# A change to a kernel

A Trainium2 kernel in Tile for eight cores. Each change is traced through the code before it is run; then its result is given, and at the end why.

## The inputs

From the reference program:

~~~python
kernel_name = 'mk_xattn_ffn_d1_seqx_r4_265d83'
~~~

The reference program's inputs, by name, type and shape, before any split over the cores:

~~~text
x: bfloat16 [16, 128, 256]
ctx_1024: bfloat16 [16, 128, 256]
L0_xattn_igate_kernel: bfloat16 [768, 8]
L0_xattn_igate_bias: bfloat16 [8]
L0_xattn_fgate_kernel: bfloat16 [768, 8]
L0_xattn_fgate_bias: bfloat16 [8]
L0_ffn_switch_w: bfloat16 [256, 8]
L0_ffn_switch_b: bfloat16 [8]
L0_ffn_w1: bfloat16 [8, 256, 1024]
L0_ffn_b1: bfloat16 [8, 1024]
L0_ffn_w2: bfloat16 [8, 1024, 256]
L0_ffn_b2: bfloat16 [8, 256]
~~~

## The kernel

This version passes the check below.

~~~python
import math
from concourse import mybir
from concourse.libnrt import CoreAddress, get_dma_mask_from_physical, logical_to_physical_core_id
A = mybir.AluOpType
AF = mybir.ActivationFunctionType
AX = mybir.AxisListType
F32 = mybir.dt.float32
BF = mybir.dt.bfloat16
U32 = mybir.dt.uint32
I16 = mybir.dt.int16
I32 = mybir.dt.int32
EN = mybir.EngineType
NEG = -1.0e30
def input_shard_spec():
    m = ("core_a", "core_b", "hbm")
    return {"x": (m, None, None), "ctx_1024": (m, None, None)}
def kernel(tc, ins, outs):
    nc = tc.nc
    with (
        tc.sbuf_pool(name="const", bufs=1) as cp,
        tc.sbuf_pool(name="work", bufs=2) as wp,
        tc.psum_pool(name="psT", bufs=2) as ppT,
        tc.psum_pool(name="psL", bufs=4) as ppL,
        tc.psum_pool(name="psQ", bufs=2) as ppQ,
        tc.manual_schedule(engines={EN.PE, EN.Activation, EN.DVE, EN.Pool, EN.SP}),
    ):
        body(tc, nc, ins, outs[0], cp, wp, {"T": ppT, "L": ppL, "Q": ppQ})
def body(tc, nc, ins, out, cp, wp, pools):
    V, S_, G_, P_ = nc.vector, nc.scalar, nc.gpsimd, nc.tensor
    cnt = [0]
    def sb(shape, dt, name):
        return cp.tile(shape, dt, name=name)
    def wk(shape, dt, name, b):
        return wp.tile(shape, dt, name=f"{name}{b}", tag=name)
    def ps(shape, dt, tag):
        cnt[0] += 1
        return pools[tag].tile(shape, dt, tag=tag, name=f"ps{cnt[0]}")
    S_.preload_act_table_set("natural_log_exp_and_others")
    xt = sb([128, 2, 256], BF, "xt")
    ct = sb([128, 2, 256], BF, "ct")
    wg = sb([128, 2, 6, 32], BF, "wg")
    gbr = sb([2, 2, 32], BF, "gbr")
    swb = sb([128, 2, 8], BF, "swb")
    sbb = sb([1, 8], BF, "sbb")
    b1r = sb([64, 128], BF, "b1r")
    b2t = sb([8, 256], BF, "b2t")
    w1t = sb([128, 8, 2, 1024], BF, "w1t")
    w2t = sb([128, 8, 8, 256], BF, "w2t")
    def load(o, i):
        nc.sync.dma_start(out=o, in_=i)
    def load_w1(e):
        load(w1t[:, e], ins["L0_ffn_w1"][e].rearrange("(k p) f -> p k f", p=128))
    def load_w2(e, f0=0, f1=8):
        load(w2t[:, e, f0:f1], ins["L0_ffn_w2"][e].rearrange("(k p) d -> p k d", p=128)[:, f0:f1])
    ones = sb([128, 128], BF, "ones")
    zb = sb([128, 256], BF, "zb")
    onesf = sb([128, 128], F32, "onesf")
    eps5 = sb([128, 1], F32, "eps5")
    kz = sb([128, 4, 2, 2, 128], BF, "kz")
    vext = sb([128, 2, 8, 41], BF, "vext")
    every = [sb([128, 8, 256], BF, f"every{b}") for b in range(2)]
    V.memset(ones[:], 1.0)
    V.memset(zb[:], 0.0)
    NM = sb([128, 128], BF, "NM")
    V.memset(NM[64:128, :], 0.0)
    V.memset(wg[:], 0.0)
    V.memset(gbr[:], 0.0)
    V.memset(onesf[:], 1.0)
    V.memset(eps5[:], 1e-5)
    V.memset(vext[:, :, :, 32:33], 1.0)
    V.memset(kz[:].bitcast(U32), 0)
    load(xt[:], ins["x"].rearrange("b p d -> p b d"))
    load(ct[:], ins["ctx_1024"].rearrange("b p d -> p b d"))
    load(wg[:, 0, :, 0:8], ins["L0_xattn_igate_kernel"].rearrange("(k p) h -> p k h", p=128))
    load(wg[:, 1, :, 0:8], ins["L0_xattn_fgate_kernel"].rearrange("(k p) h -> p k h", p=128))
    load_w1(0)
    for g, nm in enumerate(("L0_xattn_igate_bias", "L0_xattn_fgate_bias")):
        load(gbr[g : g + 1, :, 0:8], ins[nm].rearrange("(o h) -> o h", o=1).unsqueeze(1).to_broadcast([1, 2, 8]))
    load(swb[:], ins["L0_ffn_switch_w"].rearrange("(k p) e -> p k e", p=128))
    load_w2(0)
    load(sbb[:], ins["L0_ffn_switch_b"].rearrange("(o e) -> o e", o=1))
    load_w1(1)
    load(b1r[:], ins["L0_ffn_b1"].rearrange("e (k f) -> (e k) f", f=128))
    load(b2t[:], ins["L0_ffn_b2"][:, :])
    load_w2(1)
    for e in range(2, 6):
        load_w1(e)
        load_w2(e)
    load_w1(6)
    load_w1(7)
    load_w2(6)
    for f in (0, 2, 4, 6):
        load_w2(7, f, f + 2)
    ident = sb([128, 128], BF, "ident")
    G_.affine_select(out=ident[:], in_=ones[:], pattern=[[-1, 128]], compare_op=A.is_equal, fill=0.0, base=0, channel_multiplier=1)
    maskneg = sb([128, 128], BF, "maskneg")
    G_.affine_select(out=maskneg[:], in_=zb[:, 0:128], pattern=[[1, 128]], compare_op=A.is_ge, fill=NEG, base=0, channel_multiplier=-1)
    gsel = sb([2, 2, 128], BF, "gsel")
    G_.affine_select(out=gsel[:], in_=ones[0:2, :].unsqueeze(1).to_broadcast([2, 2, 128]), pattern=[[-1, 2], [0, 128]], compare_op=A.is_equal, fill=0.0, base=0, channel_multiplier=1)
    hmask = sb([128, 4], BF, "hmask")
    G_.affine_select(out=hmask[:], in_=ones[:, 0:4], pattern=[[-32, 4]], compare_op=A.is_ge, fill=0.0, base=0, channel_multiplier=1)
    G_.affine_select(out=hmask[:], in_=hmask[:], pattern=[[32, 4]], compare_op=A.is_ge, fill=0.0, base=31, channel_multiplier=-1)
    ident_f = sb([128, 128], F32, "ident_f")
    G_.affine_select(out=ident_f[:], in_=onesf[:], pattern=[[-1, 128]], compare_op=A.is_equal, fill=0.0, base=0, channel_multiplier=1)
    tri = sb([128, 128], BF, "tri")
    G_.affine_select(out=tri[:], in_=ones[:], pattern=[[1, 128]], compare_op=A.is_ge, fill=0.0, base=0, channel_multiplier=-1)
    iota = sb([128, 512], I16, "iota")
    iota8 = sb([128, 8], F32, "iota8")
    sel2 = sb([128, 64], BF, "sel2")
    xn = sb([128, 2, 256], BF, "xn")
    st = sb([128, 2, 6], F32, "st")
    mv = sb([128, 2, 2], F32, "mv")
    rs1 = sb([128, 2], F32, "rs1")
    xT = sb([128, 2, 2, 128], BF, "xT")
    kT = sb([128, 2, 2, 128], BF, "kT")
    qT = sb([128, 2, 2, 128], BF, "qT")
    px = ps([128, 2, 2, 128], F32, "T")
    pk = ps([128, 2, 2, 128], BF, "T")
    gp = ps([64, 2, 128], F32, "L")
    pl = [ps([128, 4, 128], F32, "L") for _ in range(3)]
    mneg4 = maskneg[:].unsqueeze(1).to_broadcast([128, 4, 128])
    def warm(n, t):
        for _ in range(n):
            P_.matmul(t, lhsT=zb[:, 0:128], rhs=zb[:], start=True, stop=True)
    def prefill(i):
        P_.matmul(pl[i][:], lhsT=ident[:], rhs=mneg4, start=True, stop=False)
    warm(8, pl[0][:, 0:2, :])
    for b in range(2):
        for k in range(2):
            P_.matmul(px[:, b, k, :], lhsT=xt[:, b, k * 128 : (k + 1) * 128], rhs=ident[:], start=True, stop=True)
    for b in range(2):
        for k in range(2):
            P_.transpose(pk[:, b, k, :], ct[:, b, k * 128 : (k + 1) * 128], ident[:])
    warm(2, pl[0][:, 0:2, :])
    P_.matmul(gp[:], lhsT=zb[0:1, 0:64], rhs=zb[0:1, :], start=True, stop=False)
    for b in range(2):
        V.bn_stats(st[:, b, :], xt[:, b, :])
    for b in range(2):
        V.bn_aggr(mv[:, b, :], st[:, b, :])
    S_.activation(rs1[:], mv[:, :, 1], AF.Ln, bias=eps5[:])
    S_.activation(rs1[:], rs1[:], AF.Exp, scale=-0.5)
    S_.copy(xT[:], px[:])
    V.tensor_copy(kT[:], pk[:])
    for b in range(2):
        V.tensor_scalar(out=xn[:, b, :], in0=xt[:, b, :], scalar1=mv[:, b, 0:1], scalar2=rs1[:, b : b + 1], op0=A.subtract, op1=A.mult)
    V.tensor_copy(kz[96:128, 3], kT[96:128])
    G_.tensor_copy(kz[0:32, 0], kT[0:32])
    G_.tensor_copy(kz[32:64, 1], kT[32:64])
    S_.copy(kz[64:96, 2], kT[64:96])
    pq = [ps([128, 2, 128], BF, "T") for _ in range(2)]
    def gate(g, kb, src, last=False):
        for b in range(2):
            P_.matmul(gp[32 * b : 32 * b + 32, g, :], lhsT=wg[:, g, kb, :], rhs=src[:, b, kb % 2, :], start=False, stop=last)
    for kb in (2, 4):
        for g in (1, 0):
            gate(g, kb, kT)
    for b in range(2):
        for k in range(2):
            P_.transpose(pq[b][:, k, :], xn[:, b, k * 128 : (k + 1) * 128], ident[:])
    V.tensor_copy(qT[:, 0], pq[0][:])
    S_.copy(qT[:, 1], pq[1][:])
    for kb in (3, 5):
        for g in (1, 0):
            gate(g, kb, kT)
    P_.matmul(gp[:], lhsT=gbr[:].rearrange("p a b -> p (a b)"), rhs=gsel[:].rearrange("p a b -> p (a b)"), start=False, stop=False)
    for g in (1, 0):
        for kb in (0, 1):
            gate(g, kb, qT, last=(g == 0 and kb == 1))
    V.tensor_tensor(sel2[:], ident[:, 0:64], ident[:, 64:128], op=A.add)
    az = sb([64, 128], F32, "az")
    mz = sb([64, 128], F32, "mz")
    S_.activation(az[:], gp[:, 1, :], AF.Abs)
    S_.activation(az[:], az[:], AF.Exp, scale=-1.0)
    S_.activation(az[:], az[:], AF.Ln, bias=1.0)
    V.tensor_scalar(out=mz[:], in0=gp[:, 1, :], scalar1=0.0, scalar2=None, op0=A.min)
    wbd = sb([128, 2, 4, 8], BF, "wbd")
    for k in range(2):
        G_.tensor_tensor(wbd[:, k], swb[:, k, :].unsqueeze(1).to_broadcast([128, 4, 8]), hmask[:].unsqueeze(2).to_broadcast([128, 4, 8]), op=A.mult)
    for b in range(2):
        G_.tensor_copy(vext[:, b, :, 0:32], ct[:, b, :].rearrange("p (h d) -> p h d", d=32))
    qks = sb([128, 4, 4, 128], BF, "qks")
    pqk = []
    def qk(b, half):
        t = ps([128, 4, 128], F32, "Q")
        pqk.append(t)
        for h in range(4):
            P_.matmul(t[:, h, :], lhsT=kz[:, h, b, half, :], rhs=qT[:, b, half, :], start=True, stop=True)
    def qkev(i):
        S_.activation(qks[:, i], pqk[i][:], AF.Copy, scale=1.0 / math.sqrt(32.0))
    qk(0, 0)
    qk(0, 1)
    prefill(0)
    prefill(1)
    prefill(2)
    pv = ps([128, 5, 32], F32, "T")
    for b in range(2):
        for k in range(2):
            P_.matmul(pv[:, 2 * b + k, :], lhsT=kT[:, b, k, :], rhs=wbd[:, k].rearrange("p a b -> p (a b)"), start=True, stop=True)
    pw = pv[:, 4, :].rearrange("p (a e) -> p a e", e=8)
    for b in range(2):
        for k in range(2):
            P_.matmul(pw[:, b, :], lhsT=xT[:, b, k, :], rhs=swb[:, k, :], start=(k == 0), stop=(k == 1))
    for k in range(2):
        P_.matmul(pw[:, 2, :], lhsT=ones[:], rhs=swb[:, k, :], start=(k == 0), stop=(k == 1))
    P_.matmul(pw[:, 3, :], lhsT=ones[0:1, :], rhs=sbb[:], start=True, stop=True)
    xw = sb([128, 4, 8], F32, "xw")
    qkev(0)
    qkev(1)
    qk(1, 0)
    qk(1, 1)
    cs = sb([64, 128], F32, "cs")
    g = sb([64, 128], F32, "g")
    M = sb([64, 128], F32, "M")
    Gt = sb([128, 128], BF, "Gt")
    cm = sb([64, 128], F32, "cm")
    V.tensor_tensor_scan(cs[:], mz[:], az[:], 0.0, op0=A.add, op1=A.subtract)
    V.tensor_tensor(g[:], gp[:, 0, :], cs[:], op=A.subtract)
    S_.copy(Gt[0:64, :], g[:])
    qkev(2)
    qkev(3)
    V.tensor_tensor_scan(M[:], g[:], g[:], -3.0e38, op0=A.max, op1=A.max)
    V.tensor_scalar(out=NM[0:64, :], in0=M[:], scalar1=-1.0, scalar2=None, op0=A.mult)
    V.tensor_tensor(Gt[64:128, :], g[:], Gt[0:64, :], op=A.subtract)
    V.tensor_tensor(cm[:], NM[0:64, :], cs[:], op=A.subtract)
    V.tensor_copy(vext[:, :, :, 33:41], pv[:, 0:4, :].rearrange("p (b k) (h e) -> p b (k h) e", b=2, e=8))
    V.tensor_copy(xw[:], pw)
    CT = [wk([128, 8, 128], BF, "CT", b) for b in range(2)]
    E = sb([128, 64], F32, "E")
    D = {}
    def logd(b, half):
        t = pl[2 * b + half]
        h0 = 32 * b + 4 * half
        for h in range(4):
            P_.matmul(t[:, h, :], lhsT=ident[:, h0 + h : h0 + h + 1].to_broadcast([128, 128]), rhs=NM[:], start=False, stop=False)
        P_.matmul(t[:], lhsT=Gt[:], rhs=sel2[:, h0 : h0 + 4].unsqueeze(2).to_broadcast([128, 4, 128]), start=False, stop=True)
    def expd(b, half):
        D[b, half] = wk([128, 4, 128], BF, "D", f"{b}{half}")
        S_.activation(D[b, half][:], pl[2 * b + half][:], AF.Exp)
    def cmul(b, half):
        V.tensor_tensor(CT[b][:, 4 * half : 4 * half + 4, :], qks[:, 2 * b + half], D[b, half][:], op=A.mult)
    pn = [None, None]
    def num(b):
        pn[b] = ps([128, 8, 41], F32, "T")
        for h in range(8):
            P_.matmul(pn[b][:, h, :], lhsT=CT[b][:, h, :], rhs=vext[:, b, h, :], start=True, stop=True)
    G_.iota(iota[:], pattern=[[1024, 8], [1, 64]], base=1, channel_multiplier=0)
    G_.iota(iota8[:], pattern=[[1, 8]], base=0, channel_multiplier=0, allow_small_or_imprecise_dtypes=True)
    for b in range(2):
        G_.memset(every[b][:].bitcast(U32), 0)
    x1 = sb([128, 2, 256], BF, "x1")
    xn2 = sb([128, 2, 256], BF, "xn2")
    sq, ss, n1, vv, hn, mv2, st2, rs2, nb2, tp, tr = ({} for _ in range(11))
    lg, m8, i8, nm, ix, p1, pc = ({} for _ in range(7))
    oh = sb([128, 2, 8], BF, "oh")
    S = sb([128, 2, 512], BF, "S")
    es = sb([128, 2], F32, "es")
    prob = sb([128, 2], F32, "prob")
    phl = sb([128, 2, 2], BF, "phl")
    ohp = sb([128, 2, 8], BF, "ohp")
    pslot = sb([128, 4], F32, "pslot")
    def norm_1(b):
        n1[b] = wk([128, 8], F32, "n1", b)
        V.scalar_tensor_tensor(out=n1[b][:], in0=pn[b][:, :, 32], scalar=1e-6, in1=E[:, 32 * b : 32 * b + 8], op0=A.subtract, op1=A.max, reverse0=True)
    def norm_2(b):
        V.scalar_tensor_tensor(out=n1[b][:], in0=pn[b][:, :, 32], scalar=1e-6, in1=n1[b][:], op0=A.add, op1=A.max)
    def norm_3(b):
        V.scalar_tensor_tensor(out=n1[b][:], in0=n1[b][:], scalar=1e-6, in1=n1[b][:], op0=A.mult, op1=A.mult)
    def square(b):
        sq[b] = wk([128, 8, 32], F32, "sq", b)
        S_.activation(sq[b][:], pn[b][:, :, 0:32], AF.Square)
    def norm_4(b):
        ss[b] = wk([128, 8], F32, "ss", b)
        V.tensor_reduce(ss[b][:], sq[b][:], axis=AX.X, op=A.add)
    def norm_5(b):
        vv[b] = wk([128, 8], F32, "vv", b)
        V.scalar_tensor_tensor(out=vv[b][:], in0=ss[b][:], scalar=1.0 / 32.0, in1=n1[b][:], op0=A.mult, op1=A.add)
        S_.activation(vv[b][:], vv[b][:], AF.Ln)
        S_.activation(vv[b][:], vv[b][:], AF.Exp, scale=-0.5)
    def res_a(b):
        hn[b] = wk([128, 8, 32], BF, "hn", b)
        V.tensor_tensor(hn[b][:], pn[b][:, :, 0:32], vv[b][:].unsqueeze(2).to_broadcast([128, 8, 32]), op=A.mult)
    def res_b(b, eng):
        eng.tensor_tensor(x1[:, b, :], hn[b][:].rearrange("p h d -> p (h d)"), xt[:, b, :], op=A.add)
    def stat_1(b):
        st2[b] = wk([128, 6], F32, "st2", b)
        V.bn_stats(st2[b][:], x1[:, b, :])
    def stat_2(b):
        mv2[b] = wk([128, 2], F32, "mv2", b)
        V.bn_aggr(mv2[b][:], st2[b][:])
        rs2[b] = wk([128, 1], F32, "rs2", b)
        S_.activation(rs2[b][:], mv2[b][:, 1:2], AF.Ln, bias=eps5[:])
        S_.activation(rs2[b][:], rs2[b][:], AF.Exp, scale=-0.5)
    def rout_1(b):
        tp[b] = wk([128, 8, 8], F32, "tp", b)
        V.tensor_tensor(tp[b][:], pn[b][:, :, 33:41], vv[b][:].unsqueeze(2).to_broadcast([128, 8, 8]), op=A.mult)
    def rout_2(b):
        tr[b] = wk([128, 8], F32, "tr", b)
        V.tensor_reduce(tr[b][:], tp[b][:].rearrange("p h e -> p e h"), axis=AX.X, op=A.add)
    def rout_3(b):
        V.tensor_tensor(tr[b][:], tr[b][:], xw[:, b, :], op=A.add)
    def rout_4(b):
        V.scalar_tensor_tensor(out=tr[b][:], in0=xw[:, 2, :], scalar=mv2[b][:, 0:1], in1=tr[b][:], op0=A.mult, op1=A.subtract, reverse1=True)
    def rout_5(b):
        lg[b] = wk([128, 8], F32, "lg", b)
        V.scalar_tensor_tensor(out=lg[b][:], in0=tr[b][:], scalar=rs2[b][:], in1=xw[:, 3, :], op0=A.mult, op1=A.add)
    def rout_6(b):
        m8[b] = wk([128, 8], F32, "m8", b)
        V.max(m8[b][:], lg[b][:])
    def rout_7(b):
        i8[b] = wk([128, 8], U32, "i8", b)
        V.max_index(i8[b][:], m8[b][:], lg[b][:])
    def rout_8(b):
        V.tensor_scalar(out=oh[:, b, :], in0=iota8[:], scalar1=i8[b][:, 0:1], scalar2=None, op0=A.is_equal)
    def pool_a(b):
        nm[b] = wk([128, 1], F32, "nm", b)
        G_.tensor_scalar(out=nm[b][:], in0=m8[b][:, 0:1], scalar1=-1.0, scalar2=0.0, op0=A.mult, op1=A.add)
    def slot_0(b):
        ix[b] = wk([128, 1], F32, "ix", b)
        V.tensor_scalar(out=ix[b][:], in0=i8[b][:, 0:1], scalar1=1024.0, scalar2=None, op0=A.mult)
    def pexp(b):
        ex = wk([128, 8], F32, "ex", b)
        S_.activation(ex[:], lg[b][:], AF.Exp, bias=nm[b][:], accum_out=es[:, b : b + 1])
    def nbias(b):
        nb2[b] = wk([128, 1], F32, "nb2", b)
        V.tensor_scalar(out=nb2[b][:], in0=mv2[b][:, 0:1], scalar1=rs2[b][:], scalar2=-1.0, op0=A.mult, op1=A.mult)
    def xnorm(b):
        S_.activation(xn2[:, b, :], x1[:, b, :], AF.Identity, bias=nb2[b][:], scale=rs2[b][:])
    def rank(b):
        pc[b] = ps([128, 8], F32, "L")
        for j in range(b):
            P_.matmul(pc[b][:], lhsT=ones[:], rhs=oh[:, j, :], start=(j == 0), stop=False)
        P_.matmul(pc[b][:], lhsT=tri[:], rhs=oh[:, b, :], start=(b == 0), stop=True)
    def slot_1(b):
        p1[b] = wk([128, 1], F32, "p1", b)
        jk = wk([128, 8], F32, "jk", b)
        V.scalar_tensor_tensor(out=jk[:], in0=pc[b][:], scalar=1.0, in1=oh[:, b, :], op0=A.mult, op1=A.mult, accum_out=p1[b][:])
    def slot_2(b):
        V.tensor_scalar(out=S[:, b, :], in0=iota[:], scalar1=ix[b][:], scalar2=p1[b][:], op0=A.subtract, op1=A.is_equal)
    pl.append(ps([128, 4, 128], F32, "L"))
    warm(3, pl[3][:, 0:2, :])
    prefill(3)
    logd(0, 0)
    expd(0, 0)
    logd(0, 1)
    expd(0, 1)
    cmul(0, 0)
    pe = ps([128, 64], F32, "T")
    P_.transpose(pe[:], cm[:], ident_f[0:64, 0:64])
    S_.activation(E[:], pe[:], AF.Exp)
    logd(1, 0)
    expd(1, 0)
    logd(1, 1)
    cmul(0, 1)
    num(0)
    expd(1, 1)
    cmul(1, 0)
    V.tensor_scalar(out=E[:], in0=E[:], scalar1=1e18, scalar2=1e-6, op0=A.min, op1=A.add)
    cmul(1, 1)
    num(1)
    dm = ps([128, 4, 128], F32, "L")
    warm(48, dm[:, 0:2, :])
    square(0)
    square(1)
    norm_1(0)
    norm_4(0)
    norm_2(0)
    norm_1(1)
    norm_3(0)
    norm_2(1)
    norm_5(0)
    norm_4(1)
    norm_3(1)
    res_a(0)
    norm_5(1)
    res_b(0, G_)
    rout_1(0)
    rout_2(0)
    res_a(1)
    rout_3(0)
    rout_1(1)
    res_b(1, V)
    stat_1(0)
    rout_2(1)
    stat_2(0)
    stat_1(1)
    stat_2(1)
    rout_3(1)
    rout_4(0)
    rout_5(0)
    nbias(0)
    xnorm(0)
    rout_6(0)
    rout_4(1)
    rout_5(1)
    nbias(1)
    xnorm(1)
    rout_6(1)
    rout_7(0)
    pool_a(0)
    pexp(0)
    rout_7(1)
    rout_8(0)
    rank(0)
    rout_8(1)
    rank(1)
    most = ps([128, 8], F32, "L")
    for b in range(2):
        P_.matmul(most[:], lhsT=ones[:], rhs=oh[:, b, :], start=(b == 0), stop=(b == 1))
    warm(5, dm[:, 0:2, :])
    slot_0(0)
    slot_0(1)
    slot_1(0)
    slot_1(1)
    pool_a(1)
    pexp(1)
    slot_2(0)
    slot_2(1)
    S_.preload_act_table(AF.Gelu_apprx_tanh)
    pb = ps([128, 64], BF, "T")
    P_.transpose(pb[:], b1r[:], ident[0:64, 0:64])
    b1t = sb([128, 64], F32, "b1t")
    xs = sb([128, 2, 8, 64], BF, "xs")
    pd = [ps([128, 8, 64], F32, "Q") for _ in range(2)]
    for c in range(2):
        for k in range(2):
            for b in range(2):
                P_.matmul(pd[k][:, 4 * c : 4 * c + 4], lhsT=xn2[:, b, k * 128 : (k + 1) * 128], rhs=S[:, b, 256 * c : 256 * c + 256], start=(b == 0), stop=(b == 1))
    S_.copy(xs[:, 0, 0:4], pd[0][:, 0:4])
    V.tensor_copy(xs[:, 1, 0:4], pd[1][:, 0:4])
    V.tensor_copy(b1t[:], pb[:])
    S_.copy(xs[:, 0, 4:8], pd[0][:, 4:8])
    V.tensor_copy(xs[:, 1, 4:8], pd[1][:, 4:8])
    mostf = sb([128, 1], F32, "mostf")
    mosti = sb([128, 1], I32, "mosti")
    V.tensor_reduce(mostf[:], most[:], axis=AX.X, op=A.max)
    V.tensor_copy(mosti[:], mostf[:])
    V.reciprocal(prob[:], es[:])
    V.tensor_copy(phl[:, :, 0], prob[:])
    V.tensor_tensor(phl[:, :, 1], prob[:], phl[:, :, 0], op=A.subtract)
    V.tensor_tensor(ohp[:], oh[:], prob[:].unsqueeze(2).to_broadcast([128, 2, 8]), op=A.mult)
    ST = sb([128, 2, 4, 128], BF, "ST")
    ohT = sb([8, 2, 128], BF, "ohT")
    hT = {}
    phs = {}
    def up(e):
        phs[e] = ps([128, 8, 64], F32, "L")
        for f in range(8):
            for k in range(2):
                P_.matmul(phs[e][:, f, :], lhsT=w1t[:, e, k, f * 128 : (f + 1) * 128], rhs=xs[:, k, e, :], start=(k == 0), stop=(k == 1))
    def act(e):
        q, j = divmod(e, 2)
        if j == 0:
            hT[q] = wk([128, 2, 8, 64], BF, "hT", q)
        hb = wk([128, 8, 64], F32, "hb", e)
        V.tensor_tensor(hb[:], phs[e][:], b1t[:, e * 8 : e * 8 + 8].unsqueeze(2).to_broadcast([128, 8, 64]), op=A.add)
        S_.activation(hT[q][:, j], hb[:], AF.Gelu_apprx_tanh)
    ysd = {}
    def down(q):
        py = ps([128, 256], F32, "Q")
        for f in range(8):
            for j in range(2):
                P_.matmul(py[64 * j : 64 * j + 64, :], lhsT=hT[q][:, j, f, :], rhs=w2t[:, 2 * q + j, f, :], start=(f == 0), stop=(f == 7))
        ysd[q] = [wk([128, 128], BF, f"ys{c}", q) for c in range(2)]
        for c in range(2):
            V.tensor_scalar(out=ysd[q][c][:], in0=py[:, 128 * c : 128 * c + 128], scalar1=pslot[:, q : q + 1], scalar2=None, op0=A.mult)
    def combine(q):
        for c in range(2):
            for b in range(2):
                P_.matmul(acc[b][:, 128 * c : 128 * c + 128], lhsT=ST[:, b, q, :], rhs=ysd[q][c][:], start=False, stop=(q == 3 and c == 1))
    up(0)
    up(1)
    act(0)
    act(1)
    for b in range(2):
        t = ps([128, 4, 128], BF, "L")
        for q in range(4):
            P_.transpose(t[:, q, :], S[:, b, q * 128 : (q + 1) * 128], ident[:])
        S_.copy(ST[:, b], t[:])
    po = ps([8, 2, 128], BF, "Q")
    for b in range(2):
        P_.transpose(po[:, b, :], ohp[:, b, :], ident[:])
    pp = ps([128, 4, 2], F32, "Q")
    for q in range(4):
        for b in range(2):
            P_.matmul(pp[:, q, :], lhsT=S[:, b, q * 128 : (q + 1) * 128], rhs=phl[:, b, :], start=(b == 0), stop=(b == 1))
    V.tensor_copy(ohT[:], po[:])
    V.tensor_reduce(pslot[:], pp[:], axis=AX.X, op=A.add)
    up(2)
    act(2)
    up(3)
    act(3)
    acc = [ps([128, 256], F32, "T") for _ in range(2)]
    for b in range(2):
        P_.matmul(acc[b][:], lhsT=ident[:], rhs=x1[:, b, :], start=True, stop=False)
        P_.matmul(acc[b][:], lhsT=ohT[:, b, :], rhs=b2t[:], start=False, stop=False)
    down(0)
    up(4)
    act(4)
    up(5)
    act(5)
    combine(0)
    down(1)
    up(6)
    act(6)
    up(7)
    act(7)
    combine(1)
    down(2)
    down(3)
    combine(2)
    combine(3)
    ot = [sb([128, 256], BF, f"ot{b}") for b in range(2)]
    V.tensor_copy(ot[0][:], acc[0][:])
    S_.copy(ot[1][:], acc[1][:])
    pieces = [(0, range(1, 4)), (1, range(1, 4)), (0, range(4, 8)), (1, range(4, 8))]
    ov = out.rearrange("(r b) p d -> p b r d", r=8)
    with tc.collective(replica_groups=[list(range(8))], shared_outs=[every[0][:], every[1][:]], sems=4) as cc:
        for arm in tc.SwitchCoreId([EN.Pool], n=128):
            me = arm.logical % 8
            phys = [logical_to_physical_core_id(arm.logical - me + r, arm.node_id_4) for r in range(8)]
            dst = CoreAddress.from_physical(phys[0])
            masks = [get_dma_mask_from_physical(p, phys[0]) for p in phys]
            if me == 0:
                cc.wait_entry_barrier(synchronizes=[every[0][:], every[1][:]])
            for sem, (b, senders) in zip(cc.sems, pieces):
                if me == 0:
                    cc.wait_inc(sem, sum(bin(masks[r]).count("1") for r in senders), acquire=[every[b][:, senders[0] : senders[-1] + 1, :]])
                elif me in senders:
                    cc.remote_dma(out_ap=every[b][:, me, :], in_ap=ot[b][:], remote_sem=sem, pid=dst.pnc, routing_id=dst.rid, dma_engine_mask=masks[me])
    for b in range(2):
        nc.sync.dma_start(out=ov[:, b, 0, :], in_=ot[b][:])
    for b, senders in pieces:
        lo, hi = senders[0], senders[-1] + 1
        nc.sync.dma_start(out=ov[:, b, lo:hi, :], in_=every[b][:, lo:hi, :])
~~~

## The check

Each version is built for the chip and then run in the instruction-level simulator with its race detector on. The run must end, and the outputs must be finite and agree with the reference within bounds. A version can fail by a data race, a semaphore race, a deadlock, NaN or inf, wrong values, a read of memory that it has not written, or a refusal by the build. The simulator fills memory that was never written with NaN and refuses most reads of bytes that still belong to an earlier tile. Tile gives a tile its slot at its first write; tiles of one tag take their slots in the order in which the code first writes them, while other ready work may be reordered; a deadlock over slots is found when the kernel is built.

## Change 1, to the kernel above

~~~diff
--- before.py
+++ after.py
@@ -43,7 +43,7 @@
     swb = sb([128, 2, 8], BF, "swb")
     sbb = sb([1, 8], BF, "sbb")
     b1r = sb([64, 128], BF, "b1r")
-    b2t = sb([8, 256], BF, "b2t")
+    b2t = sb([128, 256], BF, "b2t")
     w1t = sb([128, 8, 2, 1024], BF, "w1t")
     w2t = sb([128, 8, 8, 256], BF, "w2t")
     def load(o, i):
@@ -69,6 +69,7 @@
     V.memset(eps5[:], 1e-5)
     V.memset(vext[:, :, :, 32:33], 1.0)
     V.memset(kz[:].bitcast(U32), 0)
+    V.memset(b2t[:], 0.0)
     load(xt[:], ins["x"].rearrange("b p d -> p b d"))
     load(ct[:], ins["ctx_1024"].rearrange("b p d -> p b d"))
     load(wg[:, 0, :, 0:8], ins["L0_xattn_igate_kernel"].rearrange("(k p) h -> p k h", p=128))
@@ -81,7 +82,7 @@
     load(sbb[:], ins["L0_ffn_switch_b"].rearrange("(o e) -> o e", o=1))
     load_w1(1)
     load(b1r[:], ins["L0_ffn_b1"].rearrange("e (k f) -> (e k) f", f=128))
-    load(b2t[:], ins["L0_ffn_b2"][:, :])
+    load(b2t[0:8, :], ins["L0_ffn_b2"][:, :])
     load_w2(1)
     for e in range(2, 6):
         load_w1(e)
@@ -256,7 +257,8 @@
     es = sb([128, 2], F32, "es")
     prob = sb([128, 2], F32, "prob")
     phl = sb([128, 2, 2], BF, "phl")
-    ohp = sb([128, 2, 8], BF, "ohp")
+    ohp = sb([128, 2, 128], BF, "ohp")
+    G_.memset(ohp[:], 0.0)
     pslot = sb([128, 4], F32, "pslot")
     def norm_1(b):
         n1[b] = wk([128, 8], F32, "n1", b)
@@ -358,20 +360,24 @@
     cmul(1, 1)
     num(1)
     dm = ps([128, 4, 128], F32, "L")
-    warm(48, dm[:, 0:2, :])
+    pb = ps([128, 64], BF, "Q")
+    P_.transpose(pb[:], b1r[:], ident[0:64, 0:64])
+    b1t = sb([128, 64], F32, "b1t")
+    warm(30, dm[:, 0:2, :])
     square(0)
     square(1)
     norm_1(0)
     norm_4(0)
     norm_2(0)
+    norm_3(0)
     norm_1(1)
-    norm_3(0)
+    norm_5(0)
     norm_2(1)
-    norm_5(0)
     norm_4(1)
     norm_3(1)
+    norm_5(1)
+    S_.copy(b1t[:], pb[:])
     res_a(0)
-    norm_5(1)
     res_b(0, G_)
     rout_1(0)
     rout_2(0)
@@ -380,18 +386,22 @@
     rout_1(1)
     res_b(1, V)
     stat_1(0)
-    rout_2(1)
     stat_2(0)
     stat_1(1)
+    rout_2(1)
     stat_2(1)
+    acc = [ps([128, 256], F32, "T") for _ in range(2)]
+    for b in range(2):
+        P_.matmul(acc[b][:], lhsT=ident[:], rhs=x1[:, b, :], start=True, stop=False)
+    warm(14, dm[:, 0:2, :])
     rout_3(1)
     rout_4(0)
+    rout_4(1)
     rout_5(0)
     nbias(0)
     xnorm(0)
+    rout_5(1)
     rout_6(0)
-    rout_4(1)
-    rout_5(1)
     nbias(1)
     xnorm(1)
     rout_6(1)
@@ -406,7 +416,7 @@
     most = ps([128, 8], F32, "L")
     for b in range(2):
         P_.matmul(most[:], lhsT=ones[:], rhs=oh[:, b, :], start=(b == 0), stop=(b == 1))
-    warm(5, dm[:, 0:2, :])
+    warm(4, dm[:, 0:2, :])
     slot_0(0)
     slot_0(1)
     slot_1(0)
@@ -415,100 +425,118 @@
     pexp(1)
     slot_2(0)
     slot_2(1)
-    S_.preload_act_table(AF.Gelu_apprx_tanh)
-    pb = ps([128, 64], BF, "T")
-    P_.transpose(pb[:], b1r[:], ident[0:64, 0:64])
-    b1t = sb([128, 64], F32, "b1t")
-    xs = sb([128, 2, 8, 64], BF, "xs")
-    pd = [ps([128, 8, 64], F32, "Q") for _ in range(2)]
-    for c in range(2):
-        for k in range(2):
-            for b in range(2):
-                P_.matmul(pd[k][:, 4 * c : 4 * c + 4], lhsT=xn2[:, b, k * 128 : (k + 1) * 128], rhs=S[:, b, 256 * c : 256 * c + 256], start=(b == 0), stop=(b == 1))
-    S_.copy(xs[:, 0, 0:4], pd[0][:, 0:4])
-    V.tensor_copy(xs[:, 1, 0:4], pd[1][:, 0:4])
-    V.tensor_copy(b1t[:], pb[:])
-    S_.copy(xs[:, 0, 4:8], pd[0][:, 4:8])
-    V.tensor_copy(xs[:, 1, 4:8], pd[1][:, 4:8])
     mostf = sb([128, 1], F32, "mostf")
     mosti = sb([128, 1], I32, "mosti")
+    V.reciprocal(prob[:], es[:])
     V.tensor_reduce(mostf[:], most[:], axis=AX.X, op=A.max)
-    V.tensor_copy(mosti[:], mostf[:])
-    V.reciprocal(prob[:], es[:])
-    V.tensor_copy(phl[:, :, 0], prob[:])
-    V.tensor_tensor(phl[:, :, 1], prob[:], phl[:, :, 0], op=A.subtract)
-    V.tensor_tensor(ohp[:], oh[:], prob[:].unsqueeze(2).to_broadcast([128, 2, 8]), op=A.mult)
-    ST = sb([128, 2, 4, 128], BF, "ST")
-    ohT = sb([8, 2, 128], BF, "ohT")
-    hT = {}
-    phs = {}
-    def up(e):
+    G_.tensor_tensor(ohp[:, :, 0:8], oh[:], prob[:].unsqueeze(2).to_broadcast([128, 2, 8]), op=A.mult)
+    G_.tensor_copy(phl[:, :, 0], prob[:])
+    G_.tensor_tensor(phl[:, :, 1], prob[:], phl[:, :, 0], op=A.subtract)
+    G_.tensor_copy(mosti[:], mostf[:])
+    def scatter(So, xs, split):
+        for c, (lo, hi) in enumerate(split):
+            n = hi - lo
+            for k in range(2):
+                pd = ps([128, n, 64], F32, "Q" if c == 0 else "L")
+                for b in range(2):
+                    P_.matmul(pd[:], lhsT=xn2[:, b, k * 128 : (k + 1) * 128], rhs=So[:, b, 64 * lo : 64 * hi], start=(b == 0), stop=(b == 1))
+                if k == 0:
+                    S_.copy(xs[:, k, lo:hi], pd[:])
+                else:
+                    V.tensor_copy(xs[:, k, lo:hi], pd[:])
+    def slots_T(So, ST, pslot):
+        for b in range(2):
+            t = ps([128, 4, 128], BF, "L")
+            for q in range(4):
+                P_.transpose(t[:, q, :], So[:, b, q * 128 : (q + 1) * 128], ident[:])
+            S_.copy(ST[:, b], t[:])
+        pq_ = ps([128, 4, 2], F32, "Q")
+        for q in range(4):
+            for b in range(2):
+                P_.matmul(pq_[:, q, :], lhsT=So[:, b, q * 128 : (q + 1) * 128], rhs=phl[:, b, :], start=(b == 0), stop=(b == 1))
+        V.tensor_reduce(pslot[:], pq_[:], axis=AX.X, op=A.add)
+    phs, hT, ysd = {}, {}, {}
+    def up(e, xs):
         phs[e] = ps([128, 8, 64], F32, "L")
         for f in range(8):
             for k in range(2):
                 P_.matmul(phs[e][:, f, :], lhsT=w1t[:, e, k, f * 128 : (f + 1) * 128], rhs=xs[:, k, e, :], start=(k == 0), stop=(k == 1))
-    def act(e):
+    def act(e, tag=""):
         q, j = divmod(e, 2)
         if j == 0:
-            hT[q] = wk([128, 2, 8, 64], BF, "hT", q)
-        hb = wk([128, 8, 64], F32, "hb", e)
+            hT[q] = wp.tile([128, 2, 8, 64], BF, name=f"hT{q}{tag}", tag="hT")
+        hb = wp.tile([128, 8, 64], F32, name=f"hb{e}{tag}", tag="hb")
         V.tensor_tensor(hb[:], phs[e][:], b1t[:, e * 8 : e * 8 + 8].unsqueeze(2).to_broadcast([128, 8, 64]), op=A.add)
         S_.activation(hT[q][:, j], hb[:], AF.Gelu_apprx_tanh)
-    ysd = {}
-    def down(q):
+    def down(q, pslot, tag=""):
         py = ps([128, 256], F32, "Q")
         for f in range(8):
             for j in range(2):
                 P_.matmul(py[64 * j : 64 * j + 64, :], lhsT=hT[q][:, j, f, :], rhs=w2t[:, 2 * q + j, f, :], start=(f == 0), stop=(f == 7))
-        ysd[q] = [wk([128, 128], BF, f"ys{c}", q) for c in range(2)]
+        ysd[q] = [wp.tile([128, 128], BF, name=f"ys{c}{q}{tag}", tag=f"ys{c}{tag[:1]}") for c in range(2)]
         for c in range(2):
             V.tensor_scalar(out=ysd[q][c][:], in0=py[:, 128 * c : 128 * c + 128], scalar1=pslot[:, q : q + 1], scalar2=None, op0=A.mult)
-    def combine(q):
+    def combine(q, ST, last=False):
         for c in range(2):
             for b in range(2):
-                P_.matmul(acc[b][:, 128 * c : 128 * c + 128], lhsT=ST[:, b, q, :], rhs=ysd[q][c][:], start=False, stop=(q == 3 and c == 1))
-    up(0)
-    up(1)
+                P_.matmul(acc[b][:, 128 * c : 128 * c + 128], lhsT=ST[:, b, q, :], rhs=ysd[q][c][:], start=False, stop=(last and c == 1))
+    xs = sb([128, 2, 8, 64], BF, "xs")
+    ST = sb([128, 2, 4, 128], BF, "ST")
+    ohT = sb([128, 2, 128], BF, "ohT")
+    scatter(S, xs, [(0, 2), (2, 8)])
+    S_.preload_act_table(AF.Gelu_apprx_tanh)
+    up(0, xs)
     act(0)
+    up(1, xs)
     act(1)
-    for b in range(2):
-        t = ps([128, 4, 128], BF, "L")
-        for q in range(4):
-            P_.transpose(t[:, q, :], S[:, b, q * 128 : (q + 1) * 128], ident[:])
-        S_.copy(ST[:, b], t[:])
-    po = ps([8, 2, 128], BF, "Q")
+    slots_T(S, ST, pslot)
+    po = ps([128, 2, 128], BF, "Q")
     for b in range(2):
         P_.transpose(po[:, b, :], ohp[:, b, :], ident[:])
-    pp = ps([128, 4, 2], F32, "Q")
-    for q in range(4):
-        for b in range(2):
-            P_.matmul(pp[:, q, :], lhsT=S[:, b, q * 128 : (q + 1) * 128], rhs=phl[:, b, :], start=(b == 0), stop=(b == 1))
     V.tensor_copy(ohT[:], po[:])
-    V.tensor_reduce(pslot[:], pp[:], axis=AX.X, op=A.add)
-    up(2)
+    up(2, xs)
     act(2)
-    up(3)
+    up(3, xs)
     act(3)
-    acc = [ps([128, 256], F32, "T") for _ in range(2)]
-    for b in range(2):
-        P_.matmul(acc[b][:], lhsT=ident[:], rhs=x1[:, b, :], start=True, stop=False)
+    for b in range(2):
         P_.matmul(acc[b][:], lhsT=ohT[:, b, :], rhs=b2t[:], start=False, stop=False)
-    down(0)
-    up(4)
+    down(0, pslot)
+    down(1, pslot)
+    full = nc.values_load(mosti[0:1, 0:1], engines=[EN.PE, EN.Activation, EN.DVE], min_val=0, max_val=256)
+    kept = dict(ysd)
+    with tc.If(full > 64):
+        for p in range(1, 4):
+            So = wp.tile([128, 2, 512], BF, name=f"So{p}", tag="So", bufs=1)
+            xso = wp.tile([128, 2, 8, 64], BF, name=f"xso{p}", tag="xso", bufs=1)
+            STo = wp.tile([128, 2, 4, 128], BF, name=f"STo{p}", tag="STo", bufs=1)
+            pso = wp.tile([128, 4], F32, name=f"pso{p}", tag="pso", bufs=1)
+            pp1 = wp.tile([128, 2], F32, name=f"pp1{p}", tag="pp1", bufs=1)
+            for b in range(2):
+                V.tensor_scalar(out=pp1[:, b : b + 1], in0=p1[b][:], scalar1=-64.0 * p, scalar2=None, op0=A.add)
+                V.tensor_scalar(out=So[:, b, :], in0=iota[:], scalar1=ix[b][:], scalar2=pp1[:, b : b + 1], op0=A.subtract, op1=A.is_equal)
+            scatter(So, xso, [(0, 8)])
+            slots_T(So, STo, pso)
+            for q in range(4):
+                for e in (2 * q, 2 * q + 1):
+                    up(e, xso)
+                    act(e, f"o{p}")
+                down(q, pso, f"o{p}")
+                combine(q, STo)
+    ysd.update(kept)
+    up(4, xs)
     act(4)
-    up(5)
+    up(5, xs)
     act(5)
-    combine(0)
-    down(1)
-    up(6)
+    combine(0, ST)
+    up(6, xs)
     act(6)
-    up(7)
+    combine(1, ST)
+    up(7, xs)
     act(7)
-    combine(1)
-    down(2)
-    down(3)
-    combine(2)
-    combine(3)
+    down(2, pslot)
+    down(3, pslot)
+    combine(2, ST)
+    combine(3, ST, last=True)
     ot = [sb([128, 256], BF, f"ot{b}") for b in range(2)]
     V.tensor_copy(ot[0][:], acc[0][:])
     S_.copy(ot[1][:], acc[1][:])
~~~

### Trace

1. The hunks in order.
 - `b2t` grows to [128, 256], gets a DVE memset, and its load targets `b2t[0:8, :]`.
 - `ohp` becomes [128, 2, 128] with a Pool memset.
 - `pb` moves from PSUM tag T to Q, and its transpose comes ahead of `warm(30, ...)`; `b1t` is now copied by ACT.
 - The norm, rout and stat calls are reordered.
 - `acc` (tag T) and its identity matmuls move up to just after `stat_2(1)`.
 - `prob`, `ohp`, `phl` and `mosti` work moves partly to Pool.
 - Scatter, slot transposes, `up`, `act`, `down` and `combine` are rewritten as helpers with new tags `ys0o`, `ys1o`, `So`, `xso`, `STo`, `pso` and `pp1`.
 - `values_load` and `tc.If(full > 64)` are added; the tail is reordered.

2. Biases: does the 128-row contraction read unwritten bytes? `V.memset(b2t[:], 0.0)` covers all rows, and the load then overwrites rows 0 to 7, a tracked write after write. `G_.memset(ohp[:], 0.0)` covers 128 columns, then `ohp[:, :, 0:8]` is written. `po` is [128, 2, 128] BF, each half a full transpose, so `ohT` rows 8 to 127 are zero. The product is finite and equals the old 8-row product.

3. Tag T has 2 slots. First writes run px, pk, pq0, pq1, pv, pe, pn0, pn1, acc0, acc1. acc0 needs pn0 free and acc1 needs pn1 free. The readers are `square`, `norm_1`, `norm_2`, `res_a` and `rout_1`; the last, `rout_1(1)`, stands above `stat_1(0)` and so before `acc`. Could PE wait on DVE while DVE waits on PE? DVE up to `res_b(1, V)` needs only `num` and work from ACT and Pool. `rank`, the next PE result that DVE needs, comes after `acc`, so there is no cycle. Nothing later takes tag T, because `pb` left it; holding both banks to the end blocks nobody.

4. Does the long-open `acc` group lose its bits? The Trainium skill's PSUM page says a `first_mm` matmul clears bits in its whole bank over the quadrants it writes. acc0 and acc1 have a slot, hence a bank, each, and `warm(14, dm...)` writes a bank of tag L. All later matmuls on `acc` have `start=False`. The partial sums survive.

5. Tag Q has 2 slots: four pqk tiles, then pb, pd(c0,k0), pd(c0,k1), pq_, po, py0, py1. pb waits for a pqk tile read by `qkev`, which ACT issues well before. `S_.copy(b1t[:], pb[:])` follows `norm_5(1)` on ACT and waits on nothing later than the pb transpose. pq_ follows pd copies, and py0 follows the `pslot` reduce. On DVE that reduce precedes the `ohT` copy, while PE writes pq_ and then po: same order.

6. Tag L has 4 slots: gp, pl0, pl1, pl2, pl3, dm, pc0, pc1, most, pd(c1,k0), pd(c1,k1), phs0, phs1, t0, t1, phs2 and on. At pd(c1,k0) the live four are dm, pc0, pc1 and most. dm ends with `warm(4, ...)`, earlier on PE; the pc tiles end at `slot_1`, most at the `mostf` reduce. These reads stand on DVE before its scatter copies. t0 needs a pd tile freed by the copies, which ACT and DVE issue before `act(0)`. It closes.

7. Scatter shapes. First trip: lo 0, hi 2, pd is [128, 2, 64], rhs `So[:, b, 0:128]`, 128 columns. Second: lo 2, hi 8, 6 × 64 = 384 fp32 = 1536 bytes, under the 2048-byte bank. In the overflow body (0, 8) gives 512 fp32, exactly one bank. `xs` entries 0 to 1 and 2 to 7 are all written for both k before `up` reads them.

8. DVE order after the shuffles. `norm_3(0)` follows `norm_2(0)`; `norm_5(0)` follows `norm_4(0)` and `norm_3(0)`; `norm_5(1)` follows `norm_4(1)` and `norm_3(1)`. `rout_2(1)` precedes `rout_3(1)`; `rout_4(1)` follows `stat_2(1)` and `rout_3(1)`; `rout_5` follows `rs2`. Each name exists when its helper runs.

9. Pool work: are the operands legal there? `ohp`, `phl` and `mosti` read `oh`, `prob` and `mostf`, all SBUF; `most` itself, in PSUM, is reduced by DVE. The skill's GPSIMD page warns that consecutive Pool instructions are no barrier between cores; the `phl` chain works on the same partitions core by core, and Tile generates the semaphores anyway. The mixes of fp32 and bf16 and the cast to int32 are elementwise forms DVE ran before; the Trainium skill does not list a refusal for them on Pool. `prob` waits on `es`, which needs `pool_a(1)`, issued earlier on Pool.

10. The conditional. `mosti` holds the largest expert count, a whole number from 0 to 256, inside `max_val=256`. The body uses only PE, ACT and DVE, exactly the engines that load the register. Does the body disturb the normal path? It replaces `hT[0..3]`, `phs` and `ysd`. `ysd.update(kept)` restores entries 0 and 1, whose tiles have tag `ys0` or `ys1`, while body tiles use `ys0o` and `ys1o`. After the body `act(4)` makes a fresh `hT[2]` and `act(6)` a fresh `hT[3]`, so `down(2)` and `down(3)` read new tiles.

11. Body values: p = 1, rank 65: `pp1` = 1 matches iota - ix = 1. p = 3, rank 256: 256 - 192 = 64 matches the last slot. Rank 1 at p = 3 gives -191; the nearest other expert's entries lie between -1023 and -960, so there is no false hit. Each body slot is therefore used by at most one token, and `combine(q, STo)` adds it into `acc`. If the body is skipped, nothing after it reads a tile first written inside it.

12. Buffers of 2 outside. `down(0)` and `down(1)` fill both `ys` slots and free both `hT` slots. `combine(0)` and `combine(1)` come before `down(2)`, so slots 0 and 1 are free; `down(2)` and `down(3)` refill them before `combine(2)`. On PE this order has no wait on a later instruction. `combine(3, ST, last=True)` closes the group before `ot` reads.

13. SBUF: the added tiles are a few KiB each (So, xso and STo 2048 bytes each, single buffer) beside two 32 KiB weight tiles; far from about 208 KiB.

14. Weighing. The riskiest new access is the early first write of `acc` into the pn slots, closed by `rout_1(1)` and `res_a(1)` standing before it in the code. Next comes the conditional, whose tags and restored names agree. What remains is builder acceptance of `values_load`, a three-engine `If` and `bufs=1` on a tile, against which no line speaks. The forecast is a pass.

Verdict before the run: it passes the check (chance of passing: 82 in 100).

### Result

The version passed the check.

## Why change 1 passed

A near version deadlocked:

~~~text
concourse.bass_interp.DeadlockException: Deadlock detected!
Tile ys02o3_1599 (needed by I-1601, InstTensorScalarPtr from kernel.py::478) is waiting for a slot of tag 'ys0' of pool 'work' (bufs=2); all of that tag's slots are held by ys00o3_1467, ys01o3_1533.
If the tiles on a line above must be live at the same time, raise bufs= for their tag or give some of them another tag.
Core 0, ins I-1602, InstTensorScalarPtr from kernel.py::478 deadlocked waiting for instruction I-1601, InstTensorScalarPtr from kernel.py::478 to start in instruction I-1602
[cut]
~~~

From that version to this one:

~~~diff
--- before.py
+++ after.py
@@ -474,5 +474,5 @@
             for j in range(2):
                 P_.matmul(py[64 * j : 64 * j + 64, :], lhsT=hT[q][:, j, f, :], rhs=w2t[:, 2 * q + j, f, :], start=(f == 0), stop=(f == 7))
-        ysd[q] = [wp.tile([128, 128], BF, name=f"ys{c}{q}{tag}", tag=f"ys{c}") for c in range(2)]
+        ysd[q] = [wp.tile([128, 128], BF, name=f"ys{c}{q}{tag}", tag=f"ys{c}{tag[:1]}") for c in range(2)]
         for c in range(2):
             V.tensor_scalar(out=ysd[q][c][:], in0=py[:, 128 * c : 128 * c + 128], scalar1=pslot[:, q : q + 1], scalar2=None, op0=A.mult)
@@ -504,4 +504,5 @@
     down(1, pslot)
     full = nc.values_load(mosti[0:1, 0:1], engines=[EN.PE, EN.Activation, EN.DVE], min_val=0, max_val=256)
+    kept = dict(ysd)
     with tc.If(full > 64):
         for p in range(1, 4):
@@ -522,4 +523,5 @@
                 down(q, pso, f"o{p}")
                 combine(q, STo)
+    ysd.update(kept)
     up(4, xs)
     act(4)
~~~

The place most easily broken is the `ys` buffers across the conditional. `down(0, pslot)` and `down(1, pslot)` fill both slots of `ys0` and of `ys1`, and in the passing version `combine(0, ST)` and `combine(1, ST)` read them only after `tc.If(full > 64)`, so nothing releases those tiles before the body has run. In the near version the body overwrites their entries in `ysd`, so nothing reads them, and the holders that the message names are body tiles instead.

The body calls `down(q, pso, f"o{p}")`, which needs `ys` tiles of its own. In the near version these carried `tag=f"ys{c}"`, so they joined the same two-slot tag. The message shows the result: `ys02o3_1599` waits for a slot of `ys0`, and all of them are held by `ys00o3_1467` and `ys01o3_1533`. These are body tiles of p = 3. Without `kept`, the dictionary keeps pointing at body tiles after the block, so the later `combine(0, ST)` and `combine(1, ST)` read `ys00o3` and `ys01o3` and keep them alive, while `ys02o3` must be written inside the body, before those reads.

The passing version closes both halves. `tag=f"ys{c}{tag[:1]}"` gives the body the tags `ys0o` and `ys1o`, and `kept = dict(ysd)` with `ysd.update(kept)` returns entries 0 and 1 to the tiles written before the block. Each body tile is then read only by its own `combine(q, STo)`, which follows at once.

The rule that decides it comes from the message: a tile waits while every slot of its tag is held.

On a chip. No chip run of this version is shown, and a pass in the simulator leaves that open.

The trace in hindsight. Step 10 decided it: it separates `ys0o` and `ys1o` from `ys0` and `ys1` and names `ysd.update(kept)`. Step 12 adds that `down(0)` and `down(1)` fill both slots.

Step 6 lists gp before pl0, but `warm(8, pl[0][:, 0:2, :])` writes pl0 before the first matmul into gp, so pl0 takes its slot first. Nothing rests on that order: the live four that the step names at pd(c1,k0) are right. 

Step 14 left builder acceptance of `values_load`, the three-engine `If` and `bufs=1` open; the result settles these for the build. Step 9's doubt over Pool dtypes is settled for the build and the simulator only.

To carry over. When a helper that allocates tagged tiles is also called inside a conditional, check that tiles written before the block and read after it do not share a tag with the body's tiles, unless the tag has slots for all of them, and that any dictionary entry the body overwrites and through which an earlier tile is read afterwards again names that tile.
